# A change to a kernel

A Trainium2 kernel in raw Bass. Each change is traced through the code before it is run; then its result is given, and at the end why.

## The inputs

The reference program's inputs, by name, type and shape:

~~~text
x: float32 [64, 128, 256]
ctx_1024: float32 [64, 128, 256]
L0_xattn_Wq: float32 [256, 16]
L0_xattn_bq: float32 [16]
L0_xattn_Wout: float32 [256, 256]
L0_xattn_bout: float32 [256]
L0_ffn_w_gate: float32 [704, 256]
L0_ffn_w_up: float32 [704, 256]
L0_ffn_w_down: float32 [256, 704]
~~~

## The kernel

This version passes the check below. Parts that the changes do not touch are left out, as marked.

~~~python
import math
from contextlib import ExitStack
import concourse.bass as bass
from concourse import mybir
ALU = mybir.AluOpType
ACT = mybir.ActivationFunctionType
AX = mybir.AxisListType
F32 = mybir.dt.float32
F16 = mybir.dt.float16
BF16 = mybir.dt.bfloat16
U16 = mybir.dt.uint16
U32 = mybir.dt.uint32
P = 128
B, L, D = 64, 128, 256
DH = 16
HEADS = D // DH
FF = 704
K_TOP = 12
BLK = 16
NBX = D // BLK
NBH = FF // BLK
ROWS8 = L // HEADS
LN_EPS = 1e-5
KC = D // P
DCH = 2 * FF // P
LOCH = (FF + P - 1) // P
HALF = FF - (LOCH - 1) * P
UP = 1.0 + 2.0 ** -23
DOWN = 1.0 - 2.0 ** -23
SIXTH = UP / 6.0
TINY = 1e-12
# ... lines 32 to 34 left out
STICKY = 1.0 + 2.0 ** -9
ANCHOR_FLOOR = 1.6 * 512.0
ANCHOR_BIAS = math.sqrt(ANCHOR_FLOOR)
ANCHOR_SLOPE = math.sqrt(math.sqrt(1024.0) - ANCHOR_BIAS) / 1.95
TINY_FLOOR = 2.0 ** -100
X_SCALE = 2.0 ** 11
QT = 4
NQ = B // QT
AHEAD = 4
SLOT = P // QT
NO = NQ // 2
PAD = SLOT + DH
GU_CH = 2 * FF // P
SEGS = [(256 * c, 256 * min(2, GU_CH - c)) for c in range(0, GU_CH, 2)] + [(256 * GU_CH + FF * j, FF) for j in range(2)]
WCOLS = 256 * GU_CH + 2 * FF
N_GU = len(SEGS) - 2
W_FIRST = 2
NP = B // 2
IH = BLK // 2
RUN_H, RUN_X = 2 * NBH, 2 * NBX
K_H, K_HQ, K_XQ, K_W, K_R = 3, 3, 4, 4, 3
NS = 2 * (NBH + NBX)
SC0 = -2
DA = D + 1
FIRST, END = -4, NP + 4
A_BANK = (4, 6, 0, 1)
PICK_BANK = (2, 3, 5, 7)
N_PIECES = 4
def need(eng, sem, count):
    if not isinstance(count, int) or count > 0:
        eng.wait_ge(sem, count)
def high_half(ap):
    return ap.bitcast(U16).rearrange("p (n two) -> p n two", two=2)[:, :, 1]
def build(nc, x, ctx, wq, bq, wout, bout, w_gate, w_up, w_down, out):
    es = ExitStack()
    with es:
        def sb(name, shape, dt=F32):
            return es.enter_context(nc.sbuf_tensor(name, shape, dt))
        def sem(name):
            return es.enter_context(nc.semaphore(name))
        g_dram = nc.dram_tensor("g_scratch", [P, 2 * P], F32, kind="Internal").ap()
        w_dram = nc.dram_tensor("w_scratch", [P, 2 * P], F32, kind="Internal").ap()
        a_dram = nc.dram_tensor("a_scratch", [B * ROWS8, DA], F32, kind="Internal").ap()
        xs = sb("xs", [P, B, D])
        ident = sb("ident", [P, P])
        ident16 = sb("ident16", [P, P], F16)
# ... lines 81 to 111 left out
        a_rb = sb("a_rb", [P, 2, QT, 2, DH])
        wq_x = sb("wq_x", [P, KC, PAD])
        a_xT = sb("a_xT", [P, 2, 2 * QT, P])
        qT = sb("qT", [P, 2, P + 1])
# ... lines 116 to 136 left out
        sh = sb("sh", [P, 2, 2 * NS], BF16)
        sl = sb("sl", [P, 2, 2 * NS], F16)
        hb = sb("hb", [P, 2 * FF])
        y_h = sb("y_h", [P, 2 * FF])
# ... lines 141 to 146 left out
        attn = w_raw[:, 2 * FF:2 * FF + 4 * DA].rearrange("p (a t n) -> p a t n", a=2, t=2)
        xn = w_q[0][:, :].bitcast(F32)[:, 0:4 * D].rearrange("p (a n) -> p a n", a=2)
        y_x = w_raw[:, 2 * FF + 4 * DA + 2 * D:2 * FF + 4 * DA + 4 * D]
        a_xTf = a_xT[:, :, :, :].rearrange("p a c n -> p (a c n)")
        pick = w_raw[:, 0:4 * P].rearrange("p (j l) -> p j l", j=4)
        of = a_xTf[:, 4 * D:8 * D].rearrange("p (a n) -> p a n", a=4)
        sq_out = w_raw[:, 2 * FF + 4 * DA + 4 * D:2 * FF + 4 * DA + 6 * D].rearrange("p (t n) -> p t n", t=2)
        h_g = w_q[1][:, 0:2 * FF].bitcast(U16)
        z_y = w_raw[:, 2 * FF:4 * FF]
        z_c = w_q[1][:, 2 * FF:4 * FF].bitcast(U16)
        z_t = w_q[1][:, 4 * FF:6 * FF].bitcast(U16)
        ctx16 = ctx_sb[:, :, :, :].rearrange("p a t d -> p (a t d)").bitcast(F16)
        hq = ctx16[:, 0:8 * FF].rearrange("p (a t n) -> p a t n", a=2, t=2)
        xq = ctx16[:, 8 * FF:8 * FF + 8 * D].rearrange("p (a t w n) -> p a t w n", a=2, t=2, w=2)
        d_prod = ctx16[:, 4 * FF:8 * FF].bitcast(F32)
        hqT = sb("hqT", [P, 4, DCH, P], F16)
        xqT = a_xTf[:, 0:4 * D].bitcast(F16).rearrange("p (a c n) -> p a c n", a=2, n=P)
        a_cT = hqT[:, :, :, :].rearrange("p a c n -> p (a c n)").bitcast(F32)[:, 0:4 * QT * P].rearrange(
            "p (a c n) -> p a c n", a=2, n=P)
        ps = es.enter_context(nc.psum_tensor("ps", [P, 8, 512], F32))
        def bank(k):
            return ps[:, k, :]
        def bank16(k):
            return ps[:, k, :].bitcast(F16).rearrange("p (c n) -> p c n", n=P)
        s = {n: sem(n) for n in (
            "w_loaded", "d_loaded", "c_steps", "small_loaded", "late_loaded", "x_loaded0", "x_loaded1", "x_loaded2", "x_loaded3",
            "c_loaded0", "c_loaded1", "c_loaded2", "c_loaded3", "attn_loaded0", "attn_loaded1",
            "stored0", "stored1", "stored2", "stored3", "consts", "w_steps", "w_pool", "w_spread", "w_lo", "w_hi", "w_split", "root_set", "w_tr", "w_ev",
            "stats", "pool_a", "r_wide", "wq_sum", "r_ev", "wq_mid", "trx", "trc", "evx", "evc", "proj", "octet", "k_ev", "qk_ev", "v_tr", "v_ev",
            "q_bias", "g_done", "g_col", "g_ev", "g_io", "t_steps", "t_pe", "t_exp", "t_io", "a_io0", "a_io1", "a_io2", "a_io3", "m_sums", "pick_set", "picked",
            "x1_done", "sq_done", "pool_st", "xn_ready", "x_max", "sc_steps", "sh_done", "sl", "x_split", "yx_done", "x4_steps",
            "h_steps", "h_split", "yh_done", "h4_steps", "loh", "z_lo", "z_scale", "z_sh", "z_sl", "z_y", "z_split", "z_grid", "z_done", "z_out", "o_done",
            "hT0", "hT1", "hT2", "hT3", "xT0", "xT1", "gate_done", "gu_done", "sil_done", "d_done")}
        x_loaded = [s["x_loaded0"], s["x_loaded1"], s["x_loaded2"], s["x_loaded3"]]
        c_loaded = [s["c_loaded0"], s["c_loaded1"], s["c_loaded2"], s["c_loaded3"]]
        stored = [s["stored0"], s["stored1"], s["stored2"], s["stored3"]]
        a_io = [s["a_io0"], s["a_io1"], s["a_io2"], s["a_io3"]]
        hT = [s["hT0"], s["hT1"], s["hT2"], s["hT3"]]
        xT = [s["xT0"], s["xT1"]]
        attn_loaded = [s["attn_loaded0"], s["attn_loaded1"]]
        def gu_out(i):
            p = i % 2
            return ps[:, 3 * p:3 * p + 3, :].rearrange("p k n -> p (k n)")
        def chunks_of(w, g):
            o, n = SEGS[g]
            r = RUN_H if n == FF else RUN_X
            return w[:, o:o + n].rearrange("p (c ih r) -> p c ih r", ih=IH, r=r)
        def product(g):
            o, n = SEGS[g]
            return (hb if g < N_GU else d_prod)[:, FF * (g % 2):FF * (g % 2) + n]
        def runs_of(g):
            o, n = SEGS[g]
            r = RUN_H if n == FF else RUN_X
            return product(g).rearrange("p (ih c r) -> p c ih r", ih=IH, r=r)
        def scratch(w, g):
            o, n = SEGS[g]
            return w[:, FF * max(0, g - N_GU):FF * max(0, g - N_GU) + n]
        def turn(i):
            k = i - W_FIRST
            return k // 2 if k >= 0 and k % 2 == 0 and k // 2 < N_GU else None
        def seg_at(g):
            return 7 + K_W * g + (7 if g >= N_GU else 0)
        def scaled_at(g):
            return seg_at(g) + 1 if g <= N_GU else seg_at(g) - 2
        def finish_at(g):
            return seg_at(g) + (2 if g == N_GU else 1)
        def tile_of(w, t):
            return w.rearrange("p (ih t r) -> p t ih r", ih=IH, t=2)[:, t]
        def pair_ok(n):
            return 0 <= n < NP
        def tile_ok(i):
            return 0 <= i < B
        def scaled(st):
            h, x = pair_ok(st - 1), pair_ok(st + 2)
            if st == NP:
                return None
            return (0 if h else RUN_H, NS if x else RUN_H) if h or x else None
        FILLS = []
        for part in range(2):
            for kc in range(KC):
                FILLS.append(("gu", part, kc, 0))
                FILLS.append(("gu", part, kc, 1))
        for part in range(2):
            n = DCH if part == 0 else LOCH
            for c0 in range(0, n, 4):
                FILLS.append(("d", part, c0, min(4, n - c0)))
        EARLY, GU_FILLS = 4, 2 * 2 * KC
        def evacuate_weights(eng, fills):
            for f in fills:
                kind, part, a, b = FILLS[f]
                eng.wait_ge(s["w_tr"], f + 1)
                src = bank16(f % 4 if f < GU_FILLS else 6 + f % 2)
                if kind == "gu":
                    last = eng.activation(guT[part][:, a, b * FF:(b + 1) * FF].rearrange("p (ih c il) -> p c ih il", ih=IH, il=2),
                                          src.rearrange("p c n -> p (c n)")[:, b * (FF % P):b * (FF % P) + FF].rearrange(
                                              "p (c ih il) -> p c ih il", ih=IH, il=2), ACT.Copy)
                else:
                    flat = src.rearrange("p c n -> p (c n)")
                    whole = b - 1 if part == 1 and a + b == LOCH else b
                    dst = (dT_hi if part == 0 else dT_lo)[:, a:a + b, :].rearrange("p c n -> p (c n)")
                    if whole < b:
                        eng.activation(dst[0:HALF, whole * D:b * D], flat[0:HALF, whole * D:b * D], ACT.Copy)
                    last = eng.activation(dst[:, 0:whole * D], flat[:, 0:whole * D], ACT.Copy)
                last.then_inc(s["w_ev"], 1)
        block = es.enter_context(nc.Block())
        @block.sync
        def _(sp):
            def load_x(i):
                if i >= AHEAD:
                    sp.wait_ge(s["stats"], 2 * (i - AHEAD + 1))
                sp.dma_start(xs[:, QT * i:QT * (i + 1), :], x[QT * i:QT * (i + 1)].rearrange("b l d -> l b d")
                             ).then_inc(x_loaded[i % AHEAD], 16)
            def load_c(i):
                if i >= AHEAD:
                    sp.wait_ge(s["trc"], 2 * (i - AHEAD + 1))
                sp.dma_start(ctx_sb[:, i % AHEAD], ctx[QT * i:QT * (i + 1)].rearrange("b l d -> l b d")
                             ).then_inc(c_loaded[i % AHEAD], 16)
# ... lines 264 to 295 left out
            def load_attn(n):
                if n >= 4:
                    sp.wait_ge(s["x1_done"], n - 1)
                if n == 2 or n % (NP // 4) == 0:
                    sp.wait_ge(a_io[n // (NP // 4)], 16)
                for t in range(2):
                    row = (2 * n + t) * ROWS8 * DA
                    sp.dma_start(attn[:, n % 2, t, :], bass.AP(a_dram.tensor, row, [[0, HEADS], [DA, ROWS8], [1, DA]])
                                 ).then_inc(attn_loaded[n % 2], 16)
            def turn_h(i):
                if i // 2 == NP - 1:
                    sp.wait_ge(s["z_done"], i % 2 + 1)
                else:
                    if i // 2 >= NP - 3:
                        sp.wait_ge(s["z_lo"], i // 2 - NP + 4)
                    else:
                        sp.wait_ge(s["loh"], i + 1)
                    sp.wait_ge(s["h4_steps"], K_HQ * (i // 2 + 1))
                need(sp, s["d_done"], i - 3)
                sp.dma_start_transpose(hqT[:, i % 4, :, :], hq[:, (i // 2) % 2, i % 2, :]).then_inc(hT[i % 4], 16)
            def turn_x(n):
                sp.wait_ge(s["x4_steps"], K_XQ * (n + 1))
                need(sp, s["gu_done"], 2 * (n - 1))
                sp.dma_start_transpose(xqT[:, n % 2, :, :], xq[:, n % 2].rearrange("p t w n -> p (t w n)")).then_inc(xT[n % 2], 16)
            def store(q):
                sp.wait_ge(s["o_done"], q + 1)
                sp.dma_start(out[2 * q:2 * q + 2].rearrange("b l d -> l b d"), of[:, 2 * (q % 2):2 * (q % 2) + 2, :]
                             ).then_inc(stored[q % 2], 16)
            def store_last(t):
                sp.wait_ge(s["z_out"], t + 1)
                sp.dma_start(out[2 * NP - 2 + t], of[:, 2 * ((NP - 1) % 2) + t, :]).then_inc(stored[2 + t], 16)
            def store_attn(g):
                sp.wait_ge(s["t_steps"], 12 + g)
                sp.dma_start(a_dram[P * g:P * (g + 1), :], a_sb[:, g, :]).then_inc(a_io[g], 16)
            store_attn(0)
            store_attn(1)
            load_attn(2)
            store_attn(2)
            store_attn(3)
            load_attn(3)
            for st in range(FIRST, END):
                if pair_ok(st - 3) and st <= NP + 1:
                    turn_h(2 * st - 6)
                    turn_h(2 * st - 5)
                if pair_ok(st + 1):
                    turn_x(st + 1)
                if pair_ok(st - 4) and st < NP:
                    store(st - 4)
                if st == NP + 1:
                    store(NP - 4)
                    turn_h(2 * NP - 2)
                    store(NP - 3)
                    turn_h(2 * NP - 1)
                    store(NP - 2)
                    store_last(0)
                    store_last(1)
                if pair_ok(st + 6) and st + 6 >= 4:
                    load_attn(st + 6)
            sp.wait_ge(stored[0], 16 * (NP // 2))
            sp.wait_ge(stored[1], 16 * (NP // 2 - 1))
            for t in range(2):
                sp.wait_ge(stored[2 + t], 16)
        @block.gpsimd
        def _(pool):
            pool.memset(wq_sb[:], 0.0).then_inc(s["consts"], 1)
            pool.memset(bq_col[:], 0.0).then_inc(s["consts"], 1)
            pool.memset(ident[:], 0.0).then_inc(s["consts"], 1)
            pool.memset(ones[:], 1.0).then_inc(s["consts"], 1)
            pool.memset(neg_half[:], -0.5)
            pool.memset(neg_one[:], -1.0)
            pool.memset(dT_lo[:, LOCH - 1, :], 0.0)
            pool.memset(eps_sb[:], LN_EPS).then_inc(s["consts"], 1)
            pool.wait_ge(s["consts"], 5)
            pool.affine_select(out=ident[:], in_=ident[:], compare_op=ALU.not_equal, fill=1.0, base=0,
                               pattern=[[-1, P]], channel_multiplier=1).then_inc(s["consts"], 1)
            pool.wait_ge(s["consts"], 6)
            pool.tensor_copy(ident16[:], ident[:]).then_inc(s["consts"], 1)
            def w_lo(g):
                pool.wait_ge(s["w_hi"], g + 1)
                if g + 1 < N_GU:
                    pool.wait_ge(s["w_steps"], finish_at(g + 1) + 3)
                pool.tensor_tensor(chunks_of(w_q[1], g), runs_of(g), chunks_of(w_q[0], g), ALU.subtract
                                   ).then_inc(s["w_lo"], 1)
            def rstd_a(i):
                p = i % 2
                pool.wait_ge(s["stats"], 2 * (i + 1))
                nm = neg_mean[:, QT * i:QT * (i + 1)]
                pool.tensor_tensor(nm, a_mv[:, p, :, 0], neg_one[:, :], ALU.mult)
                pool.tensor_tensor(a_ve[:, p], a_mv[:, p, :, 1], eps_sb[:, :], ALU.add).then_inc(s["pool_a"], 1)
                pool.wait_ge(s["pool_a"], 2 * i + 1)
                pool.tensor_tensor(a_r[:, p], a_ve[:, p], neg_half[:, :], ALU.pow).then_inc(s["pool_a"], 1)
                pool.wait_ge(s["pool_a"], 2 * i + 2)
                need(pool, s["octet"], i // 2 - 1)
                pool.tensor_copy(a_rb[:, (i // 2) % 2, :, i % 2, :], a_r[:, p].unsqueeze(2).broadcast_to([P, QT, DH])
                                 ).then_inc(s["r_wide"], 1)
# ... lines 391 to 406 left out
            def last_low_scales(t):
                pool.wait_ge(s["z_scale"], 2 * t + 1)
                pool.wait_ge(s["z_sh"], t + 1)
                pool.wait_ge(s["z_lo"], 1)
                cols, two = slice(t * RUN_H, (t + 1) * RUN_H), "p (b two) -> p b two"
                pool.tensor_tensor(sl[:, 0, cols].rearrange(two, two=2),
                                   bm[:, 1, t * NBH:(t + 1) * NBH].unsqueeze(2).broadcast_to([P, NBH, 2]),
                                   sh[:, 0, cols].rearrange(two, two=2), ALU.subtract).then_inc(s["z_sl"], 1)
            def low_h(j):
                pool.wait_ge(s["h4_steps"], K_HQ * (j + 1))
                pool.wait_ge(s["sl"], j + 1 - SC0 + 1)
                for t in range(2):
                    need(pool, hT[2 * (j % 2) + t], 16 * (j // 2))
                for t in range(2):
                    pool.tensor_tensor(
                        hq[:, j % 2, t, FF:2 * FF].rearrange("p (ih r) -> p ih r", ih=IH),
                        h_g.bitcast(F16).rearrange("p (ih t r) -> p t ih r", ih=IH, t=2)[:, t],
                        sl[:, (j + 1) % 2, t * RUN_H:(t + 1) * RUN_H].unsqueeze(1).broadcast_to([P, IH, RUN_H]),
                        ALU.mult).then_inc(s["loh"], 1)
            def low_scales(st):
                if scaled(st):
                    n0, n1 = scaled(st)
                    m = st - SC0
                    pool.wait_ge(s["sc_steps"], 2 * m + 1)
                    need(pool, s["sl"], m)
                    pool.wait_ge(s["sh_done"], m + 1)
                    need(pool, s["x4_steps"], K_XQ * min(st + 1, NP))
                    need(pool, s["loh"], 2 * (st - 2))
                    two = "p (b two) -> p b two"
                    pool.tensor_tensor(sl[:, st % 2, 2 * n0:2 * n1].rearrange(two, two=2),
                                       bm[:, 1, n0:n1].unsqueeze(2).broadcast_to([P, n1 - n0, 2]),
                                       sh[:, st % 2, 2 * n0:2 * n1].rearrange(two, two=2), ALU.subtract).then_inc(s["sl"], 1)
            for st in range(FIRST, END):
                if st == NP:
                    low_scales(NP - 1)
                if 2 <= st < NP:
                    pool.wait_ge(s["yh_done"], st - 1)
                    pool.wait_ge(s["yx_done"], min(st + 2, NP))
                    low_scales(st - 1)
                if pair_ok(st - 3) and st < NP:
# ... lines 447 to 453 left out
                if st != 0 and pair_ok(n):
                    pool.wait_ge(s["sq_done"], n + 1)
                    need(pool, s["xn_ready"], n - 1)
                    pool.tensor_scalar(s_ve[:, n % 2], s_sq[:, n % 2], 1.0 / D, LN_EPS, ALU.mult, ALU.add).then_inc(s["pool_st"], 1)
                    pool.wait_ge(s["pool_st"], K_R * n + 1)
                    pool.tensor_tensor(s_r[:, n % 2], s_ve[:, n % 2], neg_half[:, 0:2], ALU.pow).then_inc(s["pool_st"], 1)
                    pool.wait_ge(s["pool_st"], K_R * n + 2)
                    pool.tensor_tensor(s_nmr[:, n % 2], s_nm[:, n % 2], s_r[:, n % 2], ALU.mult).then_inc(s["pool_st"], 1)
                if st == 0:
                    low_scales(st)
                n = st + 5
                if pair_ok(n) and n >= 2:
                    pool.wait_ge(attn_loaded[n % 2], 32 * (n // 2))
                    if n == 2:
                        pool.wait_ge(s["x1_done"], 2)
                    if st >= 1:
                        pool.wait_ge(s["x4_steps"], K_XQ * (st + 1) + 2)
                    else:
                        need(pool, s["yx_done"], n - 2)
# ... lines 473 to 475 left out
                    pool.tensor_tensor(s_nm[:, n % 2], neg_mean[:, 2 * n:2 * n + 2], attn[:, n % 2, :, D], ALU.add
                                       ).then_inc(s["x1_done"], 1)
        @block.scalar
        def _(act):
            def w_hi(g):
                act.wait_ge(s["w_steps"], finish_at(g) + 3)
                act.activation(chunks_of(w_q[0], g), runs_of(g), ACT.Copy).then_inc(s["w_hi"], 1)
            def split(t, c, y, done, at, unit):
                top = high_half(y).bitcast(BF16)
                act.activation(c.bitcast(BF16), top, ACT.Square, scale=ANCHOR_SLOPE * unit).then_inc(done, 1)
                act.activation(t.bitcast(F16), top, ACT.Copy, scale=STICKY * unit).then_inc(done, 1)
                act.wait_ge(done, at + 1)
                act.activation(c.bitcast(BF16), c.bitcast(BF16), ACT.Square, bias=root[:, 0:1]).then_inc(done, 1)
            def w_split(g):
                n = SEGS[g][1]
                act.wait_ge(s["w_steps"], scaled_at(g))
                if g == 0:
                    act.wait_ge(s["root_set"], 1)
                split(scratch(h_t, g), scratch(h_c, g), scratch(y_h, g), s["w_split"], 3 * g, 1.0)
            def evac_x(i, u):
                act.wait_ge(s["trx"], 2 * i + u + 1)
                need(act, s["proj"], i - 1)
                act.activation(a_xT[:, i % 2, QT * u:QT * (u + 1), :].rearrange("p c n -> p (c n)"), bank(u), ACT.Copy
                               ).then_inc(s["evx"], 1)
            def evac_c(i, u):
                act.wait_ge(s["trc"], 2 * i + u + 1)
                need(act, s["proj"], i - 1)
                act.activation(a_cT[:, i % 2, QT * u:QT * (u + 1), :].rearrange("p c n -> p (c n)"), bank(2 + u), ACT.Copy
                               ).then_inc(s["evc"], 1)
            def keep_v(g):
                act.wait_ge(s["v_tr"], g + 1)
                n = NO // 2
                for e in range(2):
                    last = act.activation(
                        v_all[:, :].rearrange("p (o e t d) -> p e o t d", e=2, t=QT, d=DH)[:, e, n * g:n * (g + 1)],
                        bank(6 - g).rearrange("p (o t e d) -> p e o t d", t=QT, e=2, d=DH)[:, e], ACT.Copy)
                last.then_inc(s["v_ev"], 1)
            for i in range(NQ):
# ... lines 514 to 520 left out
            act.wait_ge(s["g_done"], NO)
            act.activation(g_bias[:, :], bank(7)[:, P:P + 1], ACT.Copy).then_inc(s["g_col"], 1)
            act.wait_ge(s["g_col"], 1)
            act.activation(g2[:, :], bank(7)[:, 0:P], ACT.Identity, bias=g_bias[:, 0:1]).then_inc(s["g_ev"], 1)
# ... lines 525 to 534 left out
            def silu(i):
                act.wait_ge(s["gate_done"], i + 1)
                act.activation(sil[:, i % 2, :], gu_out(i)[:, 0:FF], ACT.Silu, scale=inv_gu[:, 0:1]).then_inc(s["sil_done"], 1)
            def last_split(t):
# ... lines 539 to 541 left out
                act.activation(sh[:, 0, cols].rearrange(two, two=2),
                               bm[:, 1, t * NBH:(t + 1) * NBH].unsqueeze(2).broadcast_to([P, NBH, 2]), ACT.Copy).then_inc(s["z_sh"], 1)
                act.wait_ge(s["z_y"], t + 1)
                top = tile_of(high_half(z_y).bitcast(BF16), t)
                c, tt = tile_of(z_c, t), tile_of(z_t, t)
                act.activation(c.bitcast(BF16), top, ACT.Square, scale=ANCHOR_SLOPE * X_SCALE).then_inc(s["z_split"], 1)
                act.activation(tt.bitcast(F16), top, ACT.Copy, scale=STICKY * X_SCALE).then_inc(s["z_split"], 1)
                act.wait_ge(s["z_split"], 3 * t + 1)
                act.activation(c.bitcast(BF16), c.bitcast(BF16), ACT.Square, bias=root[:, 0:1]).then_inc(s["z_split"], 1)
            def normalise_x(e):
                if pair_ok(e):
                    act.wait_ge(s["pool_st"], K_R * (e + 1))
                    need(act, s["yx_done"], e - 1)
                    for t in range(2):
                        last = act.activation(xn[:, e % 2, t * D:(t + 1) * D], xs[:, 2 * e + t, :], ACT.Identity,
                                              scale=s_r[:, e % 2, t:t + 1], bias=s_nmr[:, e % 2, t:t + 1])
                    last.then_inc(s["xn_ready"], 1)
            def square_x(b):
                if pair_ok(b):
                    act.wait_ge(s["x1_done"], b + 1)
                    need(act, s["pool_st"], K_R * (b - 2) + 1)
                    need(act, s["sq_done"], b)
                    for t in range(2):
                        last = act.activation(sq_out[:, t, :], xs[:, 2 * b + t, :], ACT.Square, bias=s_nm[:, b % 2, t:t + 1],
                                              accum_out=s_sq[:, b % 2, t:t + 1])
                    last.then_inc(s["sq_done"], 1)
            def scale_high(st):
                if scaled(st):
                    n0, n1 = scaled(st)
                    act.wait_ge(s["sc_steps"], 2 * (st - SC0) + 1)
                    need(act, s["sl"], st - SC0 - 1)
                    need(act, s["h4_steps"], K_HQ * (st - 2))
                    need(act, s["x4_steps"], K_XQ * min(st + 1, NP))
                    act.activation(sh[:, st % 2, 2 * n0:2 * n1].rearrange("p (b two) -> p b two", two=2),
                                   bm[:, 1, n0:n1].unsqueeze(2).broadcast_to([P, n1 - n0, 2]), ACT.Copy
                                   ).then_inc(s["sh_done"], 1)
            def split_x(n):
                if pair_ok(n):
                    act.wait_ge(s["yx_done"], n + 1)
                    need(act, s["x4_steps"], K_XQ * n)
                    split(x_t[:, :], x_c[:, :], y_x, s["x_split"], 3 * n, X_SCALE)
            def split_h(j):
                act.wait_ge(s["yh_done"], j + 1)
                need(act, s["h4_steps"], K_HQ * (j - 1) + 2)
                split(h_t[:, :], h_c[:, :], y_h[:, :], s["h_split"], 3 * j, X_SCALE)
            for st in range(FIRST, END):
                j, n = st - 1, st + 2
                if st < 0:
                    scale_high(st)
                    split_x(n)
                    normalise_x(st + 3)
                    square_x(st + 4)
                    if st >= -2:
                        evacuate_weights(act, range(GU_FILLS + 2 + st, GU_FILLS + 3 + st))
                elif st == 0:
                    silu(0)
                    normalise_x(st + 3)
                    square_x(st + 4)
                    scale_high(st)
                    silu(1)
                    split_x(n)
                    evacuate_weights(act, range(GU_FILLS + 2, GU_FILLS + 3))
                elif st < NP:
                    square_x(st + 4)
                    scale_high(st)
                    silu(2 * st)
                    if st == 1:
                        evacuate_weights(act, range(GU_FILLS + 3, GU_FILLS + 4))
                    normalise_x(st + 3)
                    silu(2 * st + 1)
                    split_h(j)
                    split_x(n)
                    if st == 1:
                        evacuate_weights(act, range(GU_FILLS + 4, len(FILLS)))
                elif st == NP:
                    last_split(0)
                    last_split(1)
        @block.tensor
        def _(pe):
            pe.wait_ge(s["consts"], 7)
            def turn_c(i, u):
                if u == 0:
                    pe.wait_ge(c_loaded[i % AHEAD], 16 * (i // AHEAD + 1))
                need(pe, s["evc"], 2 * (i - 1) + u + 1)
                for t in range(2):
                    for c in range(KC):
                        last = pe.transpose(bank(2 + u)[:, (2 * t + c) * P:(2 * t + c + 1) * P],
                                            ctx_sb[:, i % AHEAD, 2 * u + t, c * P:(c + 1) * P], ident[:, :])
                last.then_inc(s["trc"], 1)
            def turn_x(i, u):
                if u == 0:
                    pe.wait_ge(x_loaded[i % AHEAD], 16 * (i // AHEAD + 1))
                need(pe, s["evx"], 2 * (i - 1) + u + 1)
                for t in range(2):
                    for c in range(KC):
                        last = pe.transpose(bank(u)[:, (2 * t + c) * P:(2 * t + c + 1) * P],
                                            xs[:, QT * i + 2 * u + t, c * P:(c + 1) * P], ident[:, :])
                last.then_inc(s["trx"], 1)
            def project(i):
# ... lines 641 to 644 left out
                for dst, src, w, moved in ((bank(6), a_cT, wq_sb, s["evc"]), (bank(4 + o % 2), a_xT, wq_x, s["evx"])):
                    pe.wait_ge(moved, 2 * (i + 1))
                    for c in range(KC):
                        for t in range(QT):
                            last = pe.matmul(dst[SLOT * t:SLOT * (t + 1), 0:P], w[:, c, DH * (1 - e):DH * (1 - e) + SLOT],
                                             src[:, i % 2, KC * t + c, :], start=(e == 0 and c == 0), stop=(e == 1 and c == KC - 1),
                                             tile_position=(0, SLOT * t))
                last.then_inc(s["proj"], 1)
# ... lines 653 to 659 left out
            def spread_largest(part, dst):
                pe.wait_ge(s["w_steps"], 2 + part * (seg_at(N_GU - 1) + K_W))
                pe.matmul(dst, w_max[:, part:part + 1].broadcast_to([P, P]), ident[:, :], start=True, stop=True
                          ).then_inc(s["w_spread"], 1)
            def correlate(o):
                if o == 0:
                    pe.wait_ge(s["w_pool"], 1)
                pe.wait_ge(s["qk_ev"], o + 1)
                if o == 0:
                    pe.wait_ge(s["q_bias"], 1)
                pe.matmul(bank(7)[:, 0:P + 1], kT[:, o, :], qT[:, o % 2, :], start=(o == 0), stop=(o == NO - 1)
                          ).then_inc(s["g_done"], 1)
            def turn_v(g):
                n = NO // 2
                for o in range(n):
                    last = pe.transpose(bank(6 - g)[:, P * o:P * (o + 1)], kT[:, n * g + o, :], ident[:, :])
                last.then_inc(s["v_tr"], 1)
# ... lines 677 to 701 left out
            def transpose_weights(f):
                kind, part, a, b = FILLS[f]
                need(pe, s["w_ev"], f - 3 if f < GU_FILLS else f - 1)
                dst = bank16(f % 4 if f < GU_FILLS else 6 + f % 2)
                if kind == "gu":
                    chunks = range(0, FF // P + 1) if b == 0 else range(FF // P, GU_CH)
                    for k, c in enumerate(chunks):
                        last = pe.transpose(dst[:, k, :], w_q[part][:, 256 * c + P * a:256 * c + P * (a + 1)], ident16[:, :])
                else:
                    for k in range(b):
                        for dc in range(2):
                            c = a + k
                            o = 256 * GU_CH + FF * dc
                            if part == 0 and c == LOCH - 1:
                                pieces = [(0, FF - HALF, HALF), (HALF, 0, P - HALF)]
                            elif part == 0 and c >= LOCH:
                                pieces = [(0, c * P - FF, P)]
                            elif c == LOCH - 1:
                                pieces = [(0, FF - HALF, HALF)]
                            else:
                                pieces = [(0, c * P, P)]
                            for at, col, m in pieces:
                                last = pe.transpose(dst[at:at + m, 2 * k + dc, :],
                                                    w_q[part][:, o + col:o + col + m], ident16[:, :])
                last.then_inc(s["w_tr"], 1)
            for f in range(EARLY):
# ... lines 728 to 754 left out
                    pe.wait_ge(s["pick_set"], 2)
                    for j in range(4):
                        pe.matmul(bank(PICK_BANK[j])[:, 0:DA], pick[:, j, :], a_sb[:, 0, :], start=True, stop=True).then_inc(s["picked"], 1)
            def gu_bank(i, k):
                n0, n1 = 512 * k, min(512 * (k + 1), 2 * FF)
                dst = gu_out(i)[:, n0:n1]
                xt = xqT[:, (i // 2) % 2, 4 * (i % 2):4 * (i % 2) + 4, :]
                for c in range(KC):
                    pe.matmul(dst, xt[:, c, :], guT[0][:, c, n0:n1], start=(c == 0), stop=False)
                    pe.matmul(dst, xt[:, c, :], guT[1][:, c, n0:n1], start=False, stop=False)
                    last = pe.matmul(dst, xt[:, KC + c, :], guT[0][:, c, n0:n1], start=False, stop=(c == KC - 1))
                return last
            def down(j):
                dst = bank(6 + j % 2)[:, 0:D]
                pe.wait_ge(hT[j % 4], 16 * (j // 4 + 1))
                need(pe, s["o_done"], j // 2)
                for c in range(DCH):
                    last = pe.matmul(dst, hqT[:, j % 4, c, :], dT_hi[:, c, :], start=(c == 0), stop=(c == DCH - 1))
                    if c < LOCH:
                        pe.matmul(dst, hqT[:, j % 4, c, :], dT_lo[:, c, :], start=False, stop=False)
                last.then_inc(s["d_done"], 1)
            pe.wait_ge(s["t_steps"], 15)
            pe.wait_ge(s["w_ev"], GU_FILLS)
            pe.wait_ge(s["x1_done"], 2)
            pe.wait_ge(s["w_lo"], len(SEGS))
            for f in range(GU_FILLS, GU_FILLS + 2):
                transpose_weights(f)
            for _ in range(28):
                pe.matmul(bank(4)[:, 0:P], ones[:, :], ident[:, :], start=True, stop=True)
            def gate_and_up(i):
                pe.wait_ge(xT[(i // 2) % 2], 16 * (i // 4 + 1))
                need(pe, s["h_steps"], K_H * ((i - 2) // 2) + 1 + i % 2 if i >= 2 else 0)
                gu_bank(i, 0)
                gu_bank(i, 1).then_inc(s["gate_done"], 1)
                gu_bank(i, 2).then_inc(s["gu_done"], 1)
            for n in range(NP + 4):
                if tile_ok(2 * n - 7):
                    down(2 * n - 7)
                if pair_ok(n):
                    gate_and_up(2 * n)
                    if n == 1:
                        transpose_weights(GU_FILLS + 3)
                    gate_and_up(2 * n + 1)
                if n < 2:
                    transpose_weights(GU_FILLS + 2 + 2 * n)
                if n == 3:
                    pe.wait_ge(s["w_ev"], len(FILLS))
                if tile_ok(2 * n - 6):
                    down(2 * n - 6)
        @block.vector
        def _(dve):
            ws, n_gu = s["w_steps"], 256 * GU_CH // BLK
            def offset(c, t):
                return dve.tensor_tensor(t.bitcast(F16), c.bitcast(BF16), t.bitcast(F16), ALU.subtract)
            def grid(c, t):
                return dve.tensor_tensor(c.bitcast(F16), c.bitcast(BF16), t.bitcast(F16), ALU.subtract)
            def cols_of(g):
                return (slice(0, n_gu), 0) if g < N_GU else (slice(n_gu, WCOLS // BLK), 1)
            def w_segment(g):
                o, n = SEGS[g]
                nb, b0 = n // BLK, o // BLK
                at = seg_at(g)
                shape = [P, IH, nb, 2]
                runs = "p (ih b il) -> p ih b il"
                y = scratch(y_h, g)
                need(dve, s["w_split"], 3 * min(g, N_GU))
# ... lines 821 to 844 left out
            def stats_a(i):
                dve.wait_ge(x_loaded[i % AHEAD], 16 * (i // AHEAD + 1))
                need(dve, s["pool_a"], 2 * (i - 1))
                for t in range(QT):
                    last = dve.bn_stats(a_bst[:, i % 2, t, :], xs[:, QT * i + t, :])
                last.then_inc(s["stats"], 1)
                dve.wait_ge(s["stats"], 2 * i + 1)
                for t in range(QT):
                    last = dve.bn_aggr(a_mv[:, i % 2, t, :], a_bst[:, i % 2, t, :])
                last.then_inc(s["stats"], 1)
            def evac_qk(o):
                dve.wait_ge(s["octet"], o + 1)
                need(dve, s["g_done"], o - 1)
                out = bank(4 + o % 2)
                dve.tensor_scalar(kT[:, o, :], bank(6)[:, 0:P], bq_col[:, 0:1], None, ALU.add).then_inc(s["k_ev"], 1)
                dve.tensor_copy(qT[:, o % 2, 0:P], out[:, P:2 * P]).then_inc(s["r_ev"], 1)
                dve.wait_ge(s["r_ev"], o + 1)
                dve.tensor_tensor(qT[:, o % 2, 0:P], out[:, 0:P], qT[:, o % 2, 0:P], ALU.mult).then_inc(s["qk_ev"], 1)
            def w_prepare(part):
                cols = cols_of(part * N_GU)[0]
                at = part * (seg_at(N_GU - 1) + K_W)
                dve.wait_ge(s["d_loaded"] if part else s["w_loaded"], 16 if part else 16 * N_PIECES)
                dve.tensor_reduce(w_bm[:, cols], w_raw[:, BLK * cols.start:BLK * cols.stop].rearrange("p (b i) -> p b i", i=BLK),
                                  AX.X, ALU.max, apply_absolute_value=True).then_inc(ws, 1)
                dve.wait_ge(ws, at + 1)
                dve.tensor_reduce(w_max[:, part:part + 1], w_bm[:, cols], AX.X, ALU.max).then_inc(ws, 1)
                dve.tensor_scalar(w_s[:, cols], w_bm[:, cols], SIXTH, TINY, ALU.mult, ALU.max).then_inc(ws, 1)
                dve.wait_ge(ws, at + 3)
                dve.reciprocal(w_rs[:, cols], w_s[:, cols]).then_inc(ws, 1)
            def w_largest(part, src):
                dve.wait_ge(s["w_spread"], part + 1)
                dve.tensor_reduce(w_pow[:, part:part + 1], src, AX.X, ALU.max).then_inc(s["w_pool"], 1)
            def w_scales(part):
                one = slice(part, part + 1)
                at = part * (seg_at(N_GU - 1) + K_W)
                dve.wait_ge(s["w_pool"], part + 1)
                dve.tensor_scalar(w_pow[:, one].bitcast(U32), w_pow[:, one].bitcast(U32), 0x7F800000, None, ALU.bitwise_and
                                  ).then_inc(ws, 1)
                dve.wait_ge(ws, at + 5)
                dve.tensor_scalar(w_inv[:, one], w_pow[:, one], 2.0 ** -50, 2.0 ** -13, ALU.max, ALU.mult).then_inc(ws, 1)
                dve.wait_ge(ws, at + 6)
                dve.reciprocal(w_fac[:, one], w_inv[:, one]).then_inc(ws, 1)
# ... lines 887 to 964 left out
            for g in range(4):
                dve.wait_ge(s["t_pe"], 4 + g)
                dve.tensor_tensor(a_sb[:, g, :], bank(A_BANK[g])[:, 0:DA], bout_bc[:, :], ALU.add).then_inc(ts, 1)
                if g < 2:
# ... lines 969 to 972 left out
                    dve.tensor_tensor(x1, x1, part[:, :, 0:D], ALU.add)
                    dve.tensor_tensor(s_nm[:, g, :], neg_mean[:, 2 * g:2 * g + 2], part[:, :, D], ALU.add).then_inc(s["x1_done"], 1)
            dve.tensor_scalar(inv_out[:, :], w_inv[:, 1:2], h_tmp[:, 1:2], None, ALU.mult).then_inc(cs, 1)
            dve.wait_ge(cs, 5)
            hs, sc, h4, x4 = s["h_steps"], s["sc_steps"], s["h4_steps"], s["x4_steps"]
            runs = "p (ih b il) -> p ih b il"
            def gate_up(i):
                dve.wait_ge(s["sil_done"], i + 1)
                dve.wait_ge(s["gu_done"], i + 1)
                if i >= 2:
                    dve.wait_ge(s["yh_done"], i // 2)
                h_v = hb[:, :].rearrange("p (ih t r) -> p t ih r", ih=IH, t=2)[:, i % 2]
                split = "p (ih r) -> p ih r"
                dve.scalar_tensor_tensor(out=h_v, in0=gu_out(i)[:, FF:2 * FF].rearrange(split, ih=IH), scalar=h_in[:, 0:1],
                                         in1=sil[:, i % 2, :].rearrange(split, ih=IH), op0=ALU.mult, op1=ALU.mult
                                         ).then_inc(hs, 1)
            def times_runs(dst, q, scale, n):
                return dve.tensor_tensor(dst.rearrange("p t (ih r) -> p ih t r", ih=IH),
                                         q.bitcast(F16).rearrange("p (ih t r) -> p ih t r", ih=IH, t=2),
                                         scale.rearrange("p (t r) -> p t r", t=2).unsqueeze(1).broadcast_to([P, IH, 2, n]), ALU.mult)
            def last_scale(t):
                cols = slice(t * NBH, (t + 1) * NBH)
                dve.wait_ge(hs, K_H * (NP - 1) + 1 + t)
                dve.wait_ge(sc, 2 * (NP - SC0))
                dve.wait_ge(s["sl"], NP - SC0)
                dve.tensor_reduce(bm[:, 0, cols], tile_of(hb[:, :], t).rearrange("p ih (b il) -> p b ih il", il=2), AX.XY,
                                  ALU.max, apply_absolute_value=True).then_inc(s["z_grid"], 1)
                dve.wait_ge(s["z_grid"], t + 1)
                dve.scalar_tensor_tensor(out=bm[:, 1, cols], in0=bm[:, 0, cols], scalar=SIXTH * X_SCALE, in1=tiny[:, cols],
                                         op0=ALU.mult, op1=ALU.max).then_inc(s["z_scale"], 1)
                dve.wait_ge(s["z_scale"], 2 * t + 1)
                dve.reciprocal(bm[:, 2, cols], bm[:, 1, cols]).then_inc(s["z_scale"], 1)
            def last_y(t):
                dve.wait_ge(s["z_scale"], 2 * t + 2)
                dve.tensor_tensor(tile_of(z_y, t).rearrange("p ih (b il) -> p ih b il", il=2),
                                  tile_of(hb[:, :], t).rearrange("p ih (b il) -> p ih b il", il=2),
                                  bm[:, 2, t * NBH:(t + 1) * NBH].unsqueeze(1).unsqueeze(3).broadcast_to([P, IH, NBH, 2]), ALU.mult
                                  ).then_inc(s["z_y"], 1)
            def last_grid(t):
# ... lines 1012 to 1018 left out
                dst = hq[:, (NP - 1) % 2, t]
                for part, scale in ((0, sh), (1, sl)):
                    if part:
                        dve.wait_ge(s["z_sl"], t + 1)
# ... lines 1023 to 1025 left out
            def offset_h(p):
                dve.wait_ge(s["h_split"], 3 * (p + 1))
                offset(h_c[:, :], h_t[:, :]).then_inc(h4, 1)
            def grid_h(p):
                dve.wait_ge(h4, K_HQ * p + 1)
                need(dve, s["loh"], 2 * min(p, NP - 3))
                if p == NP - 2:
                    dve.wait_ge(s["z_lo"], 1)
                dve.tensor_tensor(h_g.bitcast(F16), h_c[:, :].bitcast(BF16), h_t[:, :].bitcast(F16), ALU.subtract).then_inc(h4, 1)
            def high_h(p):
                dve.wait_ge(h4, K_HQ * p + 2)
                for t in range(2):
                    need(dve, hT[2 * (p % 2) + t], 16 * (p // 2))
                times_runs(hq[:, p % 2, :, 0:FF], h_g, sh[:, (p + 1) % 2, 0:2 * RUN_H], RUN_H).then_inc(h4, 1)
            def low_h(p):
                dve.wait_ge(s["sl"], p + 2 - SC0)
                times_runs(hq[:, p % 2, :, FF:2 * FF], h_g, sl[:, (p + 1) % 2, 0:2 * RUN_H], RUN_H).then_inc(s["z_lo"], 1)
            def residual(q):
                dve.wait_ge(s["d_done"], 2 * q + 2)
                need(dve, stored[q % 2], 16 * (q // 2))
                dve.scalar_tensor_tensor(out=of[:, 2 * (q % 2):2 * (q % 2) + 2, :], in0=ps[:, 6:8, 0:D], scalar=inv_out[:, 0:1],
                                         in1=xs[:, 2 * q:2 * q + 2, :], op0=ALU.mult, op1=ALU.add).then_inc(s["o_done"], 1)
            def residual_last(t):
                dve.wait_ge(s["d_done"], 2 * NP - 1 + t)
                dve.wait_ge(stored[(NP - 1) % 2], 16 * ((NP - 1) // 2))
                dve.scalar_tensor_tensor(out=of[:, 2 * ((NP - 1) % 2) + t, :], in0=bank(6 + t)[:, 0:D], scalar=inv_out[:, 0:1],
                                         in1=xs[:, 2 * NP - 2 + t, :], op0=ALU.mult, op1=ALU.add).then_inc(s["z_out"], 1)
            def offset_x(xa):
                dve.wait_ge(s["x_split"], 3 * (xa + 1))
                offset(x_c[:, :], x_t[:, :]).then_inc(x4, 1)
            def grid_x(xa):
                dve.wait_ge(x4, K_XQ * xa + 1)
                grid(x_c[:, :], x_t[:, :]).then_inc(x4, 1)
            def products_x(xa):
                dve.wait_ge(x4, K_XQ * xa + 2)
                need(dve, xT[xa % 2], 16 * (xa // 2))
                dve.wait_ge(s["sl"], xa - 1 - SC0)
                times_runs(xq[:, xa % 2, :, 0, :], x_c[:, :], sh[:, xa % 2, 2 * RUN_H:2 * NS], RUN_X).then_inc(x4, 1)
                times_runs(xq[:, xa % 2, :, 1, :], x_c[:, :], sl[:, xa % 2, 2 * RUN_H:2 * NS], RUN_X).then_inc(x4, 1)
            def scaling_x(xb):
                need(dve, s["x_split"], 3 * xb)
                dve.tensor_tensor(y_x.rearrange(runs, ih=IH, il=2),
                                  xn[:, xb % 2, :].rearrange("p (b ih il) -> p ih b il", ih=IH, il=2),
                                  bm[:, 2, RUN_H:NS].unsqueeze(1).unsqueeze(3).broadcast_to([P, IH, 2 * NBX, 2]), ALU.mult
                                  ).then_inc(s["yx_done"], 1)
            def scaling_h(j):
                need(dve, s["h_split"], 3 * j)
                dve.tensor_tensor(y_h[:, :].rearrange(runs, ih=IH, il=2), hb[:, :].rearrange(runs, ih=IH, il=2),
                                  bm[:, 2, 0:RUN_H].unsqueeze(1).unsqueeze(3).broadcast_to([P, IH, 2 * NBH, 2]), ALU.mult
                                  ).then_inc(s["yh_done"], 1)
            def largest_h(j):
                dve.wait_ge(hs, K_H * j + 2)
                dve.tensor_reduce(bm[:, 0, 0:RUN_H], hb[:, :].rearrange("p (ih b il) -> p b ih il", ih=IH, il=2), AX.XY,
                                  ALU.max, apply_absolute_value=True).then_inc(hs, 1)
            def scales(st):
                if scaled(st):
                    n0, n1 = scaled(st)
                    m = st - SC0
                    need(dve, hs, K_H * st)
                    need(dve, s["x_max"], min(st + 3, NP))
                    need(dve, s["sh_done"], m)
                    need(dve, s["sl"], m)
                    dve.scalar_tensor_tensor(out=bm[:, 1, n0:n1], in0=bm[:, 0, n0:n1], scalar=SIXTH * X_SCALE, in1=tiny[:, n0:n1],
                                             op0=ALU.mult, op1=ALU.max).then_inc(sc, 1)
            def inverses(st):
                if scaled(st):
                    n0, n1 = scaled(st)
                    m = st - SC0
                    dve.wait_ge(sc, 2 * m + 1)
                    dve.reciprocal(bm[:, 2, n0:n1], bm[:, 1, n0:n1]).then_inc(sc, 1)
            def largest_x(n):
                if pair_ok(n):
                    dve.wait_ge(s["xn_ready"], n + 1)
                    dve.tensor_reduce(bm[:, 0, RUN_H:NS], xn[:, n % 2, :].rearrange("p (b i) -> p b i", i=BLK), AX.X, ALU.max,
                                      apply_absolute_value=True).then_inc(s["x_max"], 1)
            for st in range(FIRST, END):
                j, p, xa, xb = st - 1, st - 2, st + 1, st + 2
                if st <= 0 and pair_ok(xa):
                    offset_x(xa)
                    grid_x(xa)
                    products_x(xa)
                if st <= 0:
                    largest_x(xb)
                if pair_ok(j) and st < NP:
                    gate_up(2 * j)
                    gate_up(2 * j + 1)
                    largest_h(j)
                if st < NP:
                    if pair_ok(p):
                        offset_h(p)
                    scales(st)
                    if pair_ok(p):
                        grid_h(p)
                    if st >= 1 and pair_ok(xa):
                        offset_x(xa)
                    if pair_ok(p) and st < NP - 1:
                        high_h(p)
                    if st >= 1 and pair_ok(xa):
                        grid_x(xa)
                    if pair_ok(st - 4):
                        residual(st - 4)
                    inverses(st)
                    if st >= 1 and pair_ok(xa):
                        products_x(xa)
                    if scaled(st):
                        dve.wait_ge(sc, 2 * (st - SC0) + 2)
                    if pair_ok(j):
                        scaling_h(j)
                    if st == NP - 1:
                        high_h(p)
                        low_h(p)
                    if pair_ok(xb):
                        scaling_x(xb)
                    if st >= 0:
# ... lines 1140 to 1158 left out
_INS = ['x', 'ctx_1024', 'L0_xattn_Wq', 'L0_xattn_bq', 'L0_xattn_Wout', 'L0_xattn_bout', 'L0_ffn_w_gate',
        'L0_ffn_w_up', 'L0_ffn_w_down']
def kernel(**inputs):
# ... lines 1162 to 1167 left out
    for name in _INS:
        a = _np.ascontiguousarray(inputs[name])
        arrays[f"in_{name}_dram"] = a
        args.append(nc.dram_tensor(f"in_{name}_dram", a.shape, _mybir.dt.from_np(a.dtype), kind="ExternalInput").ap())
    args.append(nc.dram_tensor("out_0_dram", (B, L, D), _mybir.dt.float32, kind="ExternalOutput").ap())
# ... lines 1173 to 1176 left out
~~~

## The check

Each version is built for the chip and then run in the instruction-level simulator with its race detector on. The run must end, and the outputs must be finite and agree with the reference within bounds. A version can fail by a data race, a semaphore race, a deadlock, NaN or inf, wrong values, a read of memory that it has not written, or a refusal by the build. The simulator fills memory that was never written with NaN and refuses most reads of bytes that still belong to an earlier tile.

## Change 1, to the kernel above

~~~diff
--- before.py
+++ after.py
@@ -174,7 +174,7 @@
             "stored0", "stored1", "stored2", "stored3", "consts", "w_steps", "w_pool", "w_spread", "w_lo", "w_hi", "w_split", "root_set", "w_tr", "w_ev",
             "stats", "pool_a", "r_wide", "wq_sum", "r_ev", "wq_mid", "trx", "trc", "evx", "evc", "proj", "octet", "k_ev", "qk_ev", "v_tr", "v_ev",
             "q_bias", "g_done", "g_col", "g_ev", "g_io", "t_steps", "t_pe", "t_exp", "t_io", "a_io0", "a_io1", "a_io2", "a_io3", "m_sums", "pick_set", "picked",
-            "x1_done", "sq_done", "pool_st", "xn_ready", "x_max", "sc_steps", "sh_done", "sl", "x_split", "yx_done", "x4_steps",
+            "x1_done", "sq_done", "pool_st", "xn_ready", "x_max", "sc_steps", "sh_done", "sl", "x_split", "x_turned", "x_moved", "yx_done", "x4_steps",
             "h_steps", "h_split", "yh_done", "h4_steps", "loh", "z_lo", "z_scale", "z_sh", "z_sl", "z_y", "z_split", "z_grid", "z_done", "z_out", "o_done",
             "hT0", "hT1", "hT2", "hT3", "xT0", "xT1", "gate_done", "gu_done", "sil_done", "d_done")}
         x_loaded = [s["x_loaded0"], s["x_loaded1"], s["x_loaded2"], s["x_loaded3"]]
@@ -337,7 +337,7 @@
                 if pair_ok(st - 3) and st <= NP + 1:
                     turn_h(2 * st - 6)
                     turn_h(2 * st - 5)
-                if pair_ok(st + 1):
+                if pair_ok(st + 1) and st >= 0:
                     turn_x(st + 1)
                 if pair_ok(st - 4) and st < NP:
                     store(st - 4)
@@ -591,6 +591,11 @@
                     split_x(n)
                     normalise_x(st + 3)
                     square_x(st + 4)
+                    if st == -2:
+                        for t in range(2):
+                            act.wait_ge(s["x_turned"], t + 1)
+                            act.activation(xqT[:, 0, 4 * t:4 * t + 4, :].rearrange("p c n -> p (c n)"),
+                                           bank16(3)[:, 4 * t:4 * t + 4, :].rearrange("p c n -> p (c n)"), ACT.Copy).then_inc(s["x_moved"], 1)
                     if st >= -2:
                         evacuate_weights(act, range(GU_FILLS + 2 + st, GU_FILLS + 3 + st))
                 elif st == 0:
@@ -782,11 +787,20 @@
             for _ in range(28):
                 pe.matmul(bank(4)[:, 0:P], ones[:, :], ident[:, :], start=True, stop=True)
             def gate_and_up(i):
-                pe.wait_ge(xT[(i // 2) % 2], 16 * (i // 4 + 1))
+                if i < 2:
+                    pe.wait_ge(s["x_moved"], i + 1)
+                else:
+                    pe.wait_ge(xT[(i // 2) % 2], 16 * (i // 4 + (i // 2) % 2))
                 need(pe, s["h_steps"], K_H * ((i - 2) // 2) + 1 + i % 2 if i >= 2 else 0)
                 gu_bank(i, 0)
                 gu_bank(i, 1).then_inc(s["gate_done"], 1)
                 gu_bank(i, 2).then_inc(s["gu_done"], 1)
+            pe.wait_ge(s["x4_steps"], K_XQ)
+            for t in range(2):
+                for c in range(2 * KC):
+                    w, k = c // KC, c % KC
+                    last = pe.transpose(bank16(3)[:, 2 * KC * t + c, :], xq[:, 0, t, w, P * k:P * (k + 1)], ident16[:, :])
+                last.then_inc(s["x_turned"], 1)
             for n in range(NP + 4):
                 if tile_ok(2 * n - 7):
                     down(2 * n - 7)
@@ -1058,7 +1072,9 @@
                 grid(x_c[:, :], x_t[:, :]).then_inc(x4, 1)
             def products_x(xa):
                 dve.wait_ge(x4, K_XQ * xa + 2)
-                need(dve, xT[xa % 2], 16 * (xa // 2))
+                if xa % 2 == 0 and xa > 0:
+                    dve.wait_ge(s["x_moved"], 2)
+                need(dve, xT[xa % 2], 16 * (xa // 2 - 1 + xa % 2))
                 dve.wait_ge(s["sl"], xa - 1 - SC0)
                 times_runs(xq[:, xa % 2, :, 0, :], x_c[:, :], sh[:, xa % 2, 2 * RUN_H:2 * NS], RUN_X).then_inc(x4, 1)
                 times_runs(xq[:, xa % 2, :, 1, :], x_c[:, :], sl[:, xa % 2, 2 * RUN_H:2 * NS], RUN_X).then_inc(x4, 1)
~~~

### Trace

**Step 1. Hunks.**
- H1: adds semaphores `x_turned`, `x_moved`.
- H2: SP skips `turn_x(0)` (st = −1); `xT[0]` loses its first 16.
- H3: ACT at st = −2 copies `bank16(3)` chunks 0:4, then 4:8, into `xqT[:, 0]`; waits `x_turned` ≥ 1, 2; increments `x_moved`.
- H4: PE `gate_and_up` gets new waits; 8 fp16 transposes `xq[:, 0]` → bank 3, `x_turned` +1 after each group of 4.
- H5: DVE `products_x` gets an `x_moved` wait and a new `xT` count.

**Step 2. Counts on `xT`.** SP now issues `turn_x(n)` for n = 1..31, each adding 16 to `xT[n % 2]`. After pair n, `xT[0]` holds 16·(n/2) for even n and `xT[1]` holds 16·((n+1)/2) for odd n.
PE waits `16 * (i // 4 + (i // 2) % 2)`:
- i = 2 (n = 1): `xT[1]` ≥ 16.
- i = 4 (n = 2): `xT[0]` ≥ 16.
- i = 32 (n = 16): `xT[0]` ≥ 128.
- i = 63 (n = 31): `xT[1]` ≥ 16·(15+1) = 256.

All match the totals.
DVE overwrites `xq[:, xa % 2]` and needs pair xa−2 read, with count `16 * (xa // 2 - 1 + xa % 2)`:
- xa = 0: −16, skipped by `need`. xa = 1: 0, skipped.
- xa = 2: 0, replaced by `x_moved` ≥ 2, which follows `x_turned` = 2 and so all eight PE reads of `xq[:, 0]`.
- xa = 3: `xT[1]` ≥ 16 (pair 1). xa = 4: `xT[0]` ≥ 16 (pair 2).
- xa = 31: 16·15 = 240 (pair 29).

Two DMAs on one `xT` semaphore cannot overlap: `turn_x(n+2)` waits on `x4_steps` from `products_x(n+2)`, which waits for `turn_x(n)` to complete.

**Step 3. Waits removed with `turn_x(0)`.** These are `x4_steps` ≥ 4 and `need(sp, gu_done, −2)`, which was never emitted. PE now carries `pe.wait_ge(s["x4_steps"], K_XQ)`. `offset_x(0)`, `grid_x(0)` and the two `times_runs` give exactly 4, so `xq[:, 0]` is written before PE reads it. The later overwrite of `xqT[:, 0]` by `turn_x(2)` waits `gu_done` ≥ 2, which follows `gate_and_up(1)`, `x_moved` ≥ 2 and both ACT writes.

**Step 4. Shapes and legality.** `bank16(3)` is [128, 8, 128] fp16, 2 KiB, one bank. The chunk index is 4t + c, and chunk 4t + 2w + k holds `xq[:, 0, t, w, 128k:128k+128]`. This matches the `(t w n)` order of the DMA it replaces and the reads `xt[:, c]`, `xt[:, KC + c]` in `gu_bank`. The Trainium skill, "PSUM — Partial Sum Buffer", says a 2-byte PE transpose lands correctly when each run has unit step, even length and a 4-byte-aligned start. Runs are 128 elements at byte offsets 256·chunk, so the condition holds. ACT reads PSUM as fp16 and writes SBUF: both are permitted, since the 4-byte rule covers PSUM writes only. `ident16` is written under `consts` = 7, PE's first wait.

**Step 5. Can the new waits close a cycle?**
- PE reaches the transposes after `transpose_weights(8)`, `(9)` and 28 warm-up matmuls. Fills 8 and 9 need `w_ev` ≥ 7 and ≥ 8, and PE has already waited `w_ev` ≥ `GU_FILLS` = 8.
- `x4_steps` = 4 comes from DVE st = −1: `offset_x(0)` needs `x_split` ≥ 3, and `products_x(0)` needs `sl` ≥ 0 − 1 + 2 = 1.
- `x_split` comes from ACT `split_x(0)` at st = −2, printed before the new block. It needs `yx_done` ≥ 1 from DVE `scaling_x(0)` at st = −2, which needs `xn_ready` ≥ 1 from ACT st = −3.
- `sl` = 1 needs `low_scales(-2)` on Pool: `sc_steps` ≥ 1 and `sh_done` ≥ 1 (ACT `scale_high(-2)`, before the block). The call for st < 0 is not printed (lines 447 to 453 are left out).
- ACT's steps just before the block are `normalise_x(1)` (`pool_st` ≥ 6) and `square_x(2)` (`x1_done` ≥ 3). None of the DVE work up to `products_x(0)` waits on ACT beyond st = −2; `largest_x(1)` is listed after it.

The printed lines show no cycle.

**Step 6. Earlier users of bank 3 and of `xqT[:, 0]`.**
- Bank 3 held gu fills 3 and 7, evacuated under `w_ev` ≥ 8.
- It also held `PICK_BANK[1]` = 3, read by DVE in the g = 0 trip, ordered by `pe.wait_ge(s["x1_done"], 2)`. The lines binding `part` (969 to 972) are left out.
- The warm-up matmuls write bank 4; fills 8 and 9 write banks 6 and 7.
- `xqT` aliases `a_xTf[:, 0:1024]`, last read by PE `project`, which precedes the transposes in PE program order. The ACT write follows `x_turned`.

**Step 7. Later user of bank 3.** `gu_out(1)` covers banks 3, 4, 5. `gate_and_up(1)` waits `x_moved` ≥ 2, so both ACT reads end before `gu_bank(1, 0)` writes bank 3 with `start=True`. `gate_and_up(0)` writes banks 0 to 2 after `x_moved` ≥ 1, while the second copy reads only bank 3. It reads `xqT` chunks 0:4 while ACT writes chunks 4:8, which are disjoint SBUF bytes.

**Step 8. Bank 3 between the two groups.** Is anything placed between ACT's first copy and PE's second group?
- PE t = 0 writes chunks 0..3, bytes 0..1023 of bank 3 on all 128 partitions, then `x_turned` = 1.
- PE t = 1 writes chunks 4..7, bytes 1024..2047 of the same bank. The loop `for t in range(2)` holds no wait, so these follow at once.
- ACT t = 0 runs `act.wait_ge(s["x_turned"], 1)` and reads `bank16(3)[:, 0:4, :]`.

ACT's read waits only for the count of 1, which says nothing about the t = 1 transposes. PE's t = 1 transposes wait on nothing from ACT; `x_moved` is first waited on in `gate_and_up(0)`, after them. No earlier ACT wait implies them either: `w_tr` ≥ 9 comes after the block and covers only fill 8, which precedes them. The two accesses are unordered in both directions.

The bytes are disjoint, but the Trainium skill, "PSUM — Partial Sum Buffer", states that a TensorE write and a ScalarE read in one bank × quadrant collide even on disjoint columns, and that guarding goes by bank, not by address. Both span all four quadrants of bank 3. The overlap is also likely in time. If ACT has finished `square_x(2)` and is parked on `x_turned`, it starts its 512-element copy as PE begins four more transposes into that bank. This is a PSUM bank conflict with no ordering line.

**Step 9. ACT neighbours.** `evacuate_weights` for fill 8 now follows the copies. PE next needs `w_ev` ≥ 9 only for fill 10, after `gate_and_up(1)`, so the delay blocks nothing. The second copy waits `x_turned` ≥ 2, after all PE writes to bank 3, and is ordered.

**Step 10. Weighing.** Counts, layout, legality and deadlock checks close on the printed lines. The one open fault is the unordered pair in step 8: ACT's first read of bank 3 against PE's t = 1 transposes into bank 3. The missing order holds on every schedule, and it is met before the first gate matmul. A pass remains possible only if the detector compares byte ranges rather than banks, since the columns are disjoint and the values would then be right. The check names PSUM bank conflicts among data races, so the forecast is a data race.

Verdict before the run: it fails with a data race (chance of passing: 30 in 100).

### Result

The version failed with a data race.

~~~text
PsumBankConflict: PSUM bank conflict (core 0): Activation READ(ps) and the earlier PE WRITE(ps) both use PSUM bank 3, partitions 0-31, and nothing orders them: the earlier instruction is PE instruction #689 and engine Activation is only synchronized with PE instructions through #685.
Prior Instruction I-3746 :  PE Matmult out=[dt.float16@ps_set+3968:[[8192, 128], [1, 128]]] in=[dt.float16@ident16_set:[[128, 128], [1, 128]], dt.float16@ctx_sb_set+6528:[[8192, 128], [1, 128]]] start_tensor_calc=True stop_tensor_calc=True is_transpose=True tile_size=(128, 128) tile_position=(0, 0)  update:S[x_turned]++1
Current Instruction I-1916 : ACT Activation wait:S[x_turned]>=1 out=[dt.float16@a_xT_set:[[4096, 128], [1, 512]]] in=[dt.float16@ps_set+3072:[[8192, 128], [1, 512]], 0, 1, 0] func=ActivationFunctionType.Copy  update:S[x_moved]++1
~~~

## Trying a fix

Step 8 found this fault. PE #689 is the last transpose of the second group, and #685, where the ACT copy's knowledge ends, closes the first. The first copy of bank 3 must wait for `x_turned` of 2; PE needs no added wait.

~~~diff
--- before.py
+++ after.py
@@ -594,5 +594,5 @@
                     if st == -2:
                         for t in range(2):
-                            act.wait_ge(s["x_turned"], t + 1)
+                            act.wait_ge(s["x_turned"], 2)
                             act.activation(xqT[:, 0, 4 * t:4 * t + 4, :].rearrange("p c n -> p (c n)"),
                                            bank16(3)[:, 4 * t:4 * t + 4, :].rearrange("p c n -> p (c n)"), ACT.Copy).then_inc(s["x_moved"], 1)
~~~

Both ACT copies now follow all eight transposes, and `gate_and_up(1)` still waits for both copies before it writes bank 3. The second transpose group has no wait of its own, so the higher count closes no cycle, and 2 is its final total. `gate_and_up(0)` uses banks 0 to 2 only. The remaining risk is an order once carried by the dropped `turn_x(0)` and needed by a left-out line; that looks small. Chance of passing: 88 in 100.

The patched version passed the check.

The pass confirms that a count of 2 puts both ACT copies after all eight transposes; it was not run on a chip. The patch cures the fault, since the reader now waits for every write to its bank. It gives up the overlap of the first copy with the second group. A PE wait for `x_moved` ≥ 1 between the groups is another place to mend, untested here.

## Why change 1 failed

The deciding rule is in the Trainium skill, "PSUM — Partial Sum Buffer": two engines must be kept apart per bank × quadrant, not per address. Before the change, `turn_x(0)` filled `xqT[:, 0]` by a DMA transpose from SBUF, so this data crossed no PSUM bank. A chip would be harmed whenever the two accesses overlap in time: that page reports status 1004 and wrong data for colliding readers.

The trace in hindsight. Step 8 decided it. One sentence of step 10 is false: it says that the check names PSUM bank conflicts among data races, but the printed check lists only "a data race" and does not mention PSUM banks. The forecast it was used for was right, since the result was reported as a data race.

The first result settles the doubt in step 10: the detector compares banks, not byte ranges, since chunk 7 and chunks 0 to 3 share no bytes.

Two steps rested on left-out lines. Step 5 assumed the unprinted `low_scales` call for st < 0. Step 6 placed the DVE read of `PICK_BANK[1]` "in the g = 0 trip", although the lines binding `part` are not printed. The patched version keeps these lines and the early use of bank 3, so its simulator run supports the end without a deadlock that step 5 expects and the order that step 6 needs. It does not show in which trip DVE reads the bank.

To carry over. When a change has PE fill a PSUM bank in groups and another engine reads each group after a per-group semaphore, check whether the next group's writes land in the bank × quadrant being read. Disjoint columns do not separate them; a different bank, a different quadrant, or a wait that orders the read and those writes, on either engine, does.
